# A change to a kernel

A Trainium2 kernel in Tile for eight cores. Each change is traced through the code before it is run; then its result is given, and at the end why.

## The inputs

From the reference program:

~~~python
kernel_name = 'mk_xattn_ffn_d1_seqx_r8_073fe8'
~~~

The reference program's inputs, by name, type and shape, before any split over the cores:

~~~text
x: bfloat16 [8, 128, 256]
ctx_512: bfloat16 [8, 128, 64]
L0_xattn_Wq: bfloat16 [256, 256]
L0_xattn_Wkv_expand: bfloat16 [512, 64]
L0_xattn_Wout: bfloat16 [256, 256]
L0_ffn_gate_weight: bfloat16 [8, 256]
L0_ffn_gate_lora_A: bfloat16 [16, 256]
L0_ffn_gate_lora_B: bfloat16 [8, 16]
L0_ffn_gate_up_proj: bfloat16 [8, 256, 256]
L0_ffn_down_proj: bfloat16 [8, 128, 256]
L0_ffn_gup_lora_A: bfloat16 [8, 16, 256]
L0_ffn_gup_lora_B: bfloat16 [8, 256, 16]
L0_ffn_down_lora_A: bfloat16 [8, 16, 128]
L0_ffn_down_lora_B: bfloat16 [8, 256, 16]
~~~

## The kernel

This version passes the check below.

~~~python
from contextlib import ExitStack
import concourse.tile as tile
from concourse import mybir
from concourse.libnrt import (
    PhysicalAddress,
    get_dma_mask_from_physical,
    logical_to_physical_core_id,
)
BF = mybir.dt.bfloat16
F32 = mybir.dt.float32
U32 = mybir.dt.uint32
ALU = mybir.AluOpType
ACTF = mybir.ActivationFunctionType
AX = mybir.AxisListType
NEG = -1.0e30
def input_shard_spec():
    ax = ("core_a", "core_b", "hbm")
    return {"x": (ax, None, None), "ctx_512": (ax, None, None)}
def kernel(tc, ins, outs):
    nc = tc.nc
    out = outs[0]
    V, S, G, T = nc.vector, nc.scalar, nc.gpsimd, nc.tensor
    with ExitStack() as stack:
        sb = stack.enter_context(tc.sbuf_pool(name="sb", bufs=1))
        ps = stack.enter_context(tc.psum_pool(name="ps", bufs=1))
        def st(shape, dt=BF, name=None):
            return sb.tile(shape, dt, name=name, tag=name)
        def bank(name, tag, dt=F32):
            return ps.tile([128, 512 if dt == F32 else 1024], dt, name=name, tag=tag)
        def mm(o, l, r, start=False):
            T.matmul(o, lhsT=l, rhs=r, start=start, stop=True, skip_group_check=True)
        def evac(eng, o, i):
            if eng is S:
                S.copy(o, i)
            else:
                eng.tensor_copy(o, i)
        x_sb = st([128, 256], name="x_sb")
        ctx_sb = st([128, 64], name="ctx_sb")
        wq_sb = st([128, 2, 256], name="wq_sb")
        wkv_sb = st([128, 4, 64], name="wkv_sb")
        wout_sb = st([128, 2, 256], name="wout_sb")
        gw_sb = st([8, 256], name="gw_sb")
        gA_sb = st([16, 256], name="gA_sb")
        gBT_sb = st([16, 8], name="gBT_sb")
        gup_sb = st([128, 2, 8, 256], name="gup_sb")
        down_sb = st([128, 8, 256], name="down_sb")
        uA_sb = st([128, 256], name="uA_sb")
        uB_sb = st([128, 2, 8, 16], name="uB_sb")
        dA_sb = st([128, 128], name="dA_sb")
        dB_sb = st([128, 2, 8, 16], name="dB_sb")
        mine = st([128, 256], name="mine")
        every = st([128, 7, 256], name="every")
        ident = st([128, 128], name="ident")
        maskS = st([128, 128], name="maskS")
        maskT = st([128, 128], name="maskT")
        cmat = st([128, 2, 256], name="cmat")
        o256 = st([128, 128], name="o256")
        msk = st([128, 2], F32, name="msk")
        msk2 = st([128, 2], F32, name="msk2")
        iota8 = st([128, 2, 8], F32, name="iota8")
        mhalf = st([128, 1], F32, name="mhalf")
        eps = st([128, 1], F32, name="eps")
        vE = st([128, 16, 17], name="vE")
        dAp = st([128, 1152], name="dAp")
        ENG = mybir.EngineType
        with tc.manual_schedule():
            def ld(o, i, slow=False):
                nc.sync.dma_start(out=o, in_=i, allow_slow_non_contiguous=slow)
            ld(x_sb[:], ins["x"][0])
            S.dma_start(out=wkv_sb[:].rearrange("p c l -> p (c l)"), in_=ins["L0_xattn_Wkv_expand"][:, :].rearrange("(p c) l -> p (c l)", p=128))
            S.dma_start(out=ctx_sb[:], in_=ins["ctx_512"][0])
            ld(wq_sb[:], ins["L0_xattn_Wq"][:, :].rearrange("(c p) h -> p c h", p=128))
            ld(wout_sb[:], ins["L0_xattn_Wout"][:, :].rearrange("(c p) h -> p c h", p=128))
            ld(uA_sb[:], ins["L0_ffn_gup_lora_A"][:, :, :].rearrange("e r h -> (e r) h"))
            ld(dA_sb[:], ins["L0_ffn_down_lora_A"][:, :, :].rearrange("e r i -> (e r) i"))
            for c in range(2):
                ld(uB_sb[:, c], ins["L0_ffn_gup_lora_B"][:, c * 128:(c + 1) * 128, :].rearrange("e p r -> p e r"), slow=True)
            for c in range(2):
                ld(dB_sb[:, c], ins["L0_ffn_down_lora_B"][:, c * 128:(c + 1) * 128, :].rearrange("e p r -> p e r"), slow=True)
            ld(down_sb[:, 6:8], ins["L0_ffn_down_proj"][6:8].rearrange("e i h -> i e h"))
            for hc in range(2):
                ld(gup_sb[:, hc], ins["L0_ffn_gate_up_proj"][:, hc * 128:(hc + 1) * 128, :].rearrange("e p o -> p e o"))
            ld(down_sb[:, 0:6], ins["L0_ffn_down_proj"][0:6].rearrange("e i h -> i e h"))
            S.preload_act_table_set("natural_log_exp_and_others")
            wz = st([128, 128], name="wz")
            V.memset(wz[:], 0.0)
            V.memset(ident[:], 1.0)
            V.memset(maskS[:], 0.0)
            V.memset(maskT[:], 0.0)
            G.affine_select(out=ident[:], in_=ident[:], pattern=[[-1, 128]], compare_op=ALU.is_equal, fill=0.0, base=0, channel_multiplier=1)
            G.affine_select(out=maskS[:], in_=maskS[:], pattern=[[-1, 128]], compare_op=ALU.is_ge, fill=NEG, base=0, channel_multiplier=1)
            G.affine_select(out=maskT[:], in_=maskT[:], pattern=[[1, 128]], compare_op=ALU.is_ge, fill=NEG, base=0, channel_multiplier=-1)
            V.memset(eps[:], 1e-5)
            V.memset(mhalf[:], -0.5)
            V.memset(vE[:, :, 16:17], 1.0)
            V.memset(o256[:], 1.0 / 256.0)
            for e2 in range(2):
                V.tensor_reduce(out=msk[:, e2:e2 + 1], in_=ident[:].rearrange("p (b e d) -> p e b d", e=2, d=16)[:, e2], axis=AX.XY, op=ALU.add)
            V.memset(cmat[:], -1.0 / 256.0)
            V.tensor_scalar_mul(msk2[:], msk[:], 2.0)
            G.dma_start(out=gw_sb[:], in_=ins["L0_ffn_gate_weight"][:, :])
            G.dma_start(out=gA_sb[:], in_=ins["L0_ffn_gate_lora_A"][:, :])
            G.dma_start(out=gBT_sb[:], in_=ins["L0_ffn_gate_lora_B"][:, :].rearrange("e r -> r e"), allow_slow_non_contiguous=True)
            G.iota(iota8[:], pattern=[[0, 2], [1, 8]], base=0, channel_multiplier=0, allow_small_or_imprecise_dtypes=True)
            G.affine_select(out=cmat[:], in_=cmat[:], pattern=[[128, 2], [-1, 256]], compare_op=ALU.not_equal, fill=255.0 / 256.0, base=0, channel_multiplier=1)
            G.memset(every[:].bitcast(F32), 0.0)
            gB2 = st([16, 8], name="gB2")
            G.tensor_scalar(out=gB2[:], in0=gBT_sb[:], scalar1=2.0, scalar2=None, op0=ALU.mult)
            cstack = ExitStack()
            cc = cstack.enter_context(tc.collective(replica_groups=[list(range(8))], shared_outs=[every[:]], sems=1))
            bc4 = lambda t: t[:].unsqueeze(1).to_broadcast([128, 4, 128])
            pS, pT = {}, {}
            def warm(o, n):
                for _ in range(n):
                    mm(o, ident[:], ident[:])
            for j in range(3):
                pS[j] = bank(f"pS{j}", f"s{j}")
                mm(pS[j][:], ident[:], bc4(maskS), start=True)
            pw = bank("p_warm", "s3")
            mm(pw[:, 0:64], wz[:], wz[:, 0:64], start=True)
            bs1 = st([128, 6], F32, name="bs1")
            mv1 = st([128, 2], F32, name="mv1")
            lv1 = st([128, 1], F32, name="lv1")
            rs1 = st([128, 1], F32, name="rs1")
            nmean = st([128, 1], name="nmean")
            pmean = st([128, 1], name="pmean")
            ctxT = st([64, 128], name="ctxT")
            WkT = st([64, 256], name="WkT")
            WvT = st([64, 256], name="WvT")
            WqT = st([128, 2, 256], name="WqT")
            xcT = st([128, 256], name="xcT")
            rsh = st([128, 2], name="rsh")
            V.bn_stats(out=bs1[:], in_=x_sb[:])
            V.bn_aggr(out=mv1[:], in_=bs1[:])
            S.activation(out=lv1[:], in_=mv1[:, 1:2], func=ACTF.Ln, bias=eps[:])
            S.activation(out=rs1[:], in_=lv1[:], func=ACTF.Exp, scale=-0.5)
            V.tensor_scalar_mul(nmean[:], mv1[:, 0:1], -1.0)
            p_x = bank("p_x", "t0")
            for hc in range(2):
                mm(p_x[:, hc * 128:(hc + 1) * 128], x_sb[:, hc * 128:(hc + 1) * 128], ident[:], start=(hc == 0))
            p_kv = bank("p_kv", "m1", BF)
            for c in range(4):
                T.transpose(p_kv[0:64, c * 64:c * 64 + 64], wkv_sb[0:64, c], ident[0:64, 0:64])
            T.transpose(p_kv[0:64, 512:640], ctx_sb[:], ident[:])
            p_wq = [bank("p_wq0", "t1", BF), bank("p_wq1", "s3", BF)]
            def wqT(hc):
                for oc in range(2):
                    T.transpose(p_wq[hc][:, oc * 128:(oc + 1) * 128], wq_sb[:, oc, hc * 128:(hc + 1) * 128], ident[:])
            wqT(0)
            for hc in range(2):
                mm(p_x[:, hc * 128:(hc + 1) * 128], nmean[:].to_broadcast([128, 128]), ident[:])
            wqT(1)
            wv = lambda o: p_kv[0:64, o:o + 256].rearrange("p (c n) -> p n c", c=4)
            for a in range(2):
                evac(V, WkT[:, a * 128:(a + 1) * 128].rearrange("q (r n c) -> q r n c", r=4, n=8, c=4), wv(0).rearrange("q (r a n) c -> q a r n c", r=4, a=2)[:, a])
            evac(V, ctxT[:], p_kv[0:64, 512:640])
            V.tensor_copy(rsh[:, 0:1], rs1[:])
            V.tensor_tensor(out=rsh[:, 1:2], in0=rs1[:], in1=rsh[:, 0:1], op=ALU.subtract)
            evac(S, xcT[:], p_x[:, 0:256])
            for hc in range(2):
                evac(V, WqT[:, hc].rearrange("p (a r x) -> p a r x", a=2, r=4), p_wq[hc][:, 0:256].rearrange("p (r a x) -> p a r x", r=4, a=2))
            pk = bank("p_k", "m0")
            for a in range(2):
                mm(pk[:, a * 128:(a + 1) * 128], WkT[:, a * 128:(a + 1) * 128], ctxT[:], start=(a == 0))
            kM = st([128, 2, 2, 128], name="kM")
            pkv = pk[:, 0:256].rearrange("p (a k) -> p a k", a=2)
            for e2 in range(2):
                S.activation(out=kM[:, :, e2], in_=pkv, func=ACTF.Copy, scale=msk[:, e2:e2 + 1])
            pq = bank("p_q", "t1")
            for i in range(2):
                mm(pq[:, 256:384], rsh[:, i:i + 1].to_broadcast([128, 128]), ident[:], start=(i == 0))
            for hc in range(2):
                for a in range(2):
                    mm(pq[:, a * 128:(a + 1) * 128], WqT[:, hc, a * 128:(a + 1) * 128], xcT[:, hc * 128:(hc + 1) * 128])
            V.tensor_scalar_mul(pmean[:], nmean[:], -1.0)
            rsB = st([128, 128], F32, name="rsB")
            evac(V, rsB[:], pq[:, 256:384])
            qT = st([128, 2, 128], name="qT")
            V.tensor_tensor(out=qT[:], in0=pq[:, 0:256].rearrange("p (a t) -> p a t", a=2), in1=rsB[:].unsqueeze(1).to_broadcast([128, 2, 128]), op=ALU.mult)
            for c in range(4):
                T.transpose(p_kv[0:64, 256 + c * 64:320 + c * 64], wkv_sb[64:128, c], ident[64:128, 64:128])
            evac(S, WvT[:].rearrange("q (n c) -> q n c", c=4), wv(256))
            def t_mask(j, tag):
                pT[j] = bank(f"pT{j}", tag)
                mm(pT[j][:], ident[:], bc4(maskT), start=True)
            pS[3] = bank("pS3", "s3")
            mm(pS[3][:], ident[:], bc4(maskS), start=True)
            for a in range(2):
                for j in range(4):
                    mm(pS[j][:, a * 256:(a + 1) * 256], qT[32 * j:32 * j + 32, a], kM[32 * j:32 * j + 32, a].rearrange("p e k -> p (e k)"))
            negm = st([128, 4, 4], name="negm")
            pj = {}
            def red(j):
                V.tensor_reduce(out=negm[:, j], in_=pS[j][:].rearrange("p (c k) -> p c k", c=4), axis=AX.X, op=ALU.max, negate=True)
            def madd_exp(j):
                for c in range(4):
                    mm(pT[j][:, c * 128:(c + 1) * 128], negm[:, j, c:c + 1].to_broadcast([128, 128]), ident[:])
                pj[j] = st([128, 4, 128], name=f"P{j}")
                S.activation(out=pj[j][:].rearrange("p c k -> p (c k)"), in_=pT[j][:], func=ACTF.Exp, scale=0.25)
            oN = st([128, 16, 16], name="oN")
            rcp = st([128, 16], F32, name="rcp")
            pO = {}
            def pvmm(j):
                if j % 2 == 0:
                    pO[j // 2] = bank(f"pO{j // 2}", ("t1", "m0")[j // 2])
                for c in range(4):
                    h = 4 * (j % 2) + c
                    mm(pO[j // 2][:, h * 17:(h + 1) * 17], pj[j][:, c], vE[:, 4 * j + c], start=(h == 0))
            def norm(i, mid=lambda: None):
                pOv = pO[i][:, 0:136].rearrange("p (h d) -> p h d", d=17)
                V.reciprocal(rcp[:, 8 * i:8 * i + 8], pOv[:, :, 16])
                mid()
                V.tensor_tensor(out=oN[:, 8 * i:8 * i + 8], in0=pOv[:, :, 0:16], in1=rcp[:, 8 * i:8 * i + 8].unsqueeze(2).to_broadcast([128, 8, 16]), op=ALU.mult)
            red(0)
            red(1)
            for j, t in enumerate(("t0", "m0", "t1", "m1")):
                t_mask(j, t)
            for a in range(2):
                for e2 in range(2):
                    for j in range(4):
                        c = a * 2 + e2
                        mm(pT[j][:, c * 128:(c + 1) * 128], kM[32 * j:32 * j + 32, a, e2], qT[32 * j:32 * j + 32, a])
            gF = st([128, 2, 8], F32, name="gF")
            gC = st([128, 2, 8], F32, name="gC")
            ghl = st([128, 2, 2, 8], name="ghl")
            gT = st([128, 2, 2, 8], name="gT")
            Wg2 = st([128, 2, 9], name="Wg2")
            p_v = bank("p_v", "s0")
            p_g = p_v[:, 400:512]
            for hc in range(2):
                mm(p_g[:, hc * 8:hc * 8 + 8], gw_sb[:, hc * 128:(hc + 1) * 128], ident[0:8, 0:8], start=(hc == 0))
                mm(p_g[:, hc * 8:hc * 8 + 8], gA_sb[:, hc * 128:(hc + 1) * 128], gB2[:])
            evac(S, gF[:].rearrange("p a e -> p (a e)"), p_g[:, 0:16])
            evac(G, ghl[:, 0], gF[:])
            G.tensor_tensor(out=ghl[:, 1], in0=gF[:], in1=ghl[:, 0], op=ALU.subtract)
            G.memset(dAp[:], 0.0)
            madd_exp(0)
            mm(p_v[:, 0:256], ctxT[:], WvT[:])
            madd_exp(1)
            red(2)
            WoC = st([128, 2, 256], name="WoC")
            p_wc = bank("p_wc", "s1")
            for a in range(2):
                for oc in range(2):
                    mm(p_wc[:, a * 256:(a + 1) * 256], wout_sb[:, oc, a * 128:(a + 1) * 128], cmat[:, oc], start=(a == 0 and oc == 0))
            madd_exp(2)
            red(3)
            for i in range(2):
                for hc in range(2):
                    mm(p_g[:, 32:40], o256[:], ghl[:, i, hc])
            madd_exp(3)
            dAm = st([128, 2, 128], name="dAm")
            V.tensor_tensor(out=gC[:], in0=gF[:], in1=p_g[:, 32:40].unsqueeze(1).to_broadcast([128, 2, 8]), op=ALU.subtract)
            evac(V, vE[:, :, 0:16], p_v[:, 0:256].rearrange("p (h d) -> p h d", d=16))
            evac(G, gT[:, 0], gC[:])
            G.tensor_tensor(out=gT[:, 1], in0=gC[:], in1=gT[:, 0], op=ALU.subtract)
            for e2 in range(2):
                G.tensor_scalar(out=dAm[:, e2], in0=dA_sb[:], scalar1=msk[:, e2:e2 + 1], scalar2=None, op0=ALU.mult)
            evac(V, WoC[:].rearrange("p a b -> p (a b)"), p_wc[:])
            pvmm(0)
            pvmm(1)
            norm(0)
            dB2 = st([128, 256], name="dB2")
            uB2 = st([128, 2, 256], name="uB2")
            uAT = st([128, 2, 128], name="uAT")
            p_l = bank("p_l", "s2", BF)
            for c in range(2):
                T.transpose(p_l[:, c * 128:128 + c * 128], dB_sb[:, c].rearrange("p e r -> p (e r)"), ident[:])
                T.transpose(p_l[:, 256 + c * 128:384 + c * 128], uB_sb[:, c].rearrange("p e r -> p (e r)"), ident[:])
            S.activation(out=dB2[:], in_=p_l[:, 0:256], func=ACTF.Copy, scale=2.0)
            def uB(eng, e2):
                if eng is S:
                    S.activation(out=uB2[:, e2], in_=p_l[:, 256:512], func=ACTF.Copy, scale=msk2[:, e2:e2 + 1])
                else:
                    V.tensor_scalar(out=uB2[:, e2], in0=p_l[:, 256:512], scalar1=msk2[:, e2:e2 + 1], scalar2=None, op0=ALU.mult)
            uB(S, 0)
            S.preload_act_table_set("silu_and_others")
            pvmm(2)
            px2 = bank("px2", "t0")
            for hc in range(2):
                o = px2[:, hc * 128:(hc + 1) * 128]
                mm(o, x_sb[:, hc * 128:(hc + 1) * 128], ident[:], start=(hc == 0))
                mm(o, nmean[:].to_broadcast([128, 128]), ident[:])
            px = bank("px", "s3")
            mm(px[:, 0:256], ident[:], x_sb[:], start=True)
            pvmm(3)
            pot = [bank("p_oT0", "s0", BF), bank("p_oT1", "s1", BF)]
            oT = st([128, 2, 128], name="oT")
            def oTt(a):
                T.transpose(pot[a][:, 0:128], oN[:, 8 * a:8 * a + 8].rearrange("p h d -> p (h d)"), ident[:])
            def oTe(a):
                evac(V, oT[:, a], pot[a][:, 0:128])
            oTt(0)
            norm(1, lambda: oTe(0))
            mm(px[:, 0:256], ident[:], nmean[:].to_broadcast([128, 256]))
            mm(px[:, 264:265], ident[:], pmean[:])
            for hc in range(2):
                for i in range(2):
                    mm(px[:, 256:264], xcT[:, hc * 128:(hc + 1) * 128], gT[:, i, hc])
            Dm = st([128, 2, 256], name="Dm")
            p_d = bank("p_d", "m1")
            mm(p_d[:], ident[:], down_sb[:, 6:8].rearrange("p e h -> p (e h)"), start=True)
            for e2 in range(2):
                mm(p_d[:, e2 * 256:(e2 + 1) * 256], dAm[96:128, e2], dB2[96:128])
            oTt(1)
            def x2mm(a):
                for hc in range(2):
                    mm(px2[:, hc * 128:(hc + 1) * 128], WoC[:, a, hc * 128:(hc + 1) * 128], oT[:, a])
                mm(px[:, 0:256], oT[:, a], WoC[:, a])
            x2mm(0)
            p_g2 = pot[0][:].bitcast(F32)[:, 400:512]
            for a in range(2):
                for oc in range(2):
                    w = wout_sb[:, oc, a * 128:(a + 1) * 128]
                    mm(p_g2[:, a * 9:a * 9 + 8], w, gT[:, 0, oc], start=(a == 0 and oc == 0))
                    mm(p_g2[:, a * 9 + 8:a * 9 + 9], w, o256[:, 0:1])
            oTe(1)
            evac(V, Wg2[:].rearrange("p a e -> p (a e)"), p_g2[:, 0:18])
            x2mm(1)
            for a in range(2):
                mm(px[:, 256:265], oT[:, a], Wg2[:, a])
            for c in range(2):
                T.transpose(p_l[:, 640 + c * 128:768 + c * 128], uA_sb[:, c * 128:(c + 1) * 128], ident[:])
            T.transpose(p_l[:, 512:640], dA_sb[:], ident[:])
            uB(V, 1)
            evac(V, uAT[:].rearrange("p a b -> p (a b)"), p_l[:, 640:896])
            x2T = st([128, 2, 128], name="x2T")
            evac(S, x2T[:].rearrange("p a b -> p (a b)"), px2[:, 0:256])
            evac(S, Dm[:].rearrange("p e h -> p (e h)"), p_d[:])
            bs2 = st([128, 6], F32, name="bs2")
            mv2 = st([128, 2], F32, name="mv2")
            ve2 = st([128, 1], F32, name="ve2")
            rs2 = st([128, 1], F32, name="rs2")
            mx = st([128, 8], F32, name="mx")
            ix = st([128, 8], U32, name="ix")
            ixf = st([128, 2], F32, name="ixf")
            dz = st([128, 1], F32, name="dz")
            th = st([128, 1], F32, name="th")
            m12 = st([128, 2, 8], F32, name="m12")
            msum = st([128, 8], F32, name="msum")
            mdif = st([128, 8], F32, name="mdif")
            wt = st([128, 8], F32, name="wt")
            mean2 = st([128, 1], F32, name="mean2")
            V.bn_stats(out=bs2[:], in_=px[:, 0:256])
            V.max(out=mx[:], in_=px[:, 256:264])
            V.bn_aggr(out=mv2[:], in_=bs2[:])
            V.tensor_scalar_add(ve2[:], mv2[:, 1:2], 1e-5)
            G.tensor_tensor(out=rs2[:], in0=ve2[:], in1=mhalf[:], op=ALU.pow)
            V.max_index(out=ix[:], in_max=mx[:], in_values=px[:, 256:264])
            V.tensor_scalar(out=dz[:], in0=mx[:, 0:1], scalar1=mx[:, 1:2], scalar2=0.5, op0=ALU.subtract, op1=ALU.mult)
            V.tensor_copy(ixf[:], ix[:, 0:2])
            V.tensor_copy(dAp[:].rearrange("p (e x) -> p e x", x=144)[:, :, 0:16], p_l[:, 512:640].rearrange("p (e r) -> p e r", r=16))
            V.tensor_tensor(out=m12[:], in0=iota8[:], in1=ixf[:].unsqueeze(2).to_broadcast([128, 2, 8]), op=ALU.is_equal)
            V.tensor_copy(mean2[:], px[:, 264:265])
            V.tensor_tensor(out=msum[:], in0=m12[:, 0], in1=m12[:, 1], op=ALU.add)
            V.tensor_tensor(out=mdif[:], in0=m12[:, 0], in1=m12[:, 1], op=ALU.subtract)
            V.tensor_scalar(out=msum[:], in0=msum[:], scalar1=rs2[:], scalar2=0.5, op0=ALU.mult, op1=ALU.mult)
            V.tensor_scalar(out=mdif[:], in0=mdif[:], scalar1=rs2[:], scalar2=0.5, op0=ALU.mult, op1=ALU.mult)
            pm = px2[:, 256:384]
            for hc in range(2):
                mm(pm, uAT[:, hc], x2T[:, hc], start=(hc == 0))
            mT = st([128, 128], name="mT")
            evac(S, mT[:], pm)
            pgs = [bank(f"pg{q}", t) for q, t in enumerate(("s0", "s1", "t1", "m1"))]
            def gup(q, hc, start=False):
                mm(pgs[q][:], x2T[:, hc], gup_sb[:, hc, 2 * q:2 * q + 2].rearrange("p e o -> p (e o)"), start=start)
            gup(0, 0, True)
            gup(0, 1)
            for q in range(4):
                mm(pgs[q][:], mT[32 * q:32 * q + 32], uB2[32 * q:32 * q + 32].rearrange("p e o -> p (e o)"), start=(q >= 1))
            for q in (1, 2, 3):
                for hc in range(2):
                    gup(q, hc)
            sg, hw, ph, hT = {}, {}, {}, {}
            pz = bank("pz", "m0")
            def silu(q):
                sg[q] = st([128, 2, 128], name=f"sg{q}")
                S.activation(out=sg[q][:], in_=pgs[q][:].rearrange("p (e c i) -> p e c i", e=2, c=2)[:, :, 0], func=ACTF.Silu, scale=rs2[:])
            def gate(q):
                hw[q] = st([128, 2, 128], name=f"hw{q}")
                ph[q] = bank(f"ph{q}", ("s2", "t0", "s0", "s1")[q], BF)
                for e2 in range(2):
                    e = 2 * q + e2
                    V.scalar_tensor_tensor(out=hw[q][:, e2], in0=sg[q][:, e2], scalar=wt[:, e:e + 1], in1=pgs[q][:, e2 * 256 + 128:e2 * 256 + 256], op0=ALU.mult, op1=ALU.mult)
                    T.transpose(ph[q][:, e2 * 128:(e2 + 1) * 128], hw[q][:, e2], ident[:])
            def hTe(q):
                hT[q] = st([128, 2, 128], name=f"hT{q}")
                evac(S, hT[q][:].rearrange("p e t -> p (e t)"), ph[q][:, 0:256])
            def down(q):
                for e2 in range(2):
                    e = 2 * q + e2
                    if q < 3:
                        mm(pz[:, 0:128], dAp[:, e * 128:(e + 1) * 128], hT[q][:, e2], start=(e == 0))
                for e2 in range(2):
                    mm(px[:, 0:256], hT[q][:, e2], down_sb[:, 2 * q + e2] if q < 3 else Dm[:, e2])
            S.activation(out=th[:], in_=dz[:], func=ACTF.Tanh, scale=rs2[:])
            silu(0)
            V.scalar_tensor_tensor(out=wt[:], in0=mdif[:], scalar=th[:], in1=msum[:], op0=ALU.mult, op1=ALU.add)
            silu(1)
            gate(0)
            silu(2)
            gate(1)
            silu(3)
            hTe(0)
            gate(2)
            hTe(1)
            down(0)
            hTe(2)
            gate(3)
            down(1)
            hTe(3)
            down(2)
            zT = st([128, 128], name="zT")
            evac(V, zT[:], pz[:, 0:128])
            down(3)
            mm(px[:, 0:256], zT[:], dB2[:])
            V.tensor_scalar(out=mine[:], in0=px[:, 0:256], scalar1=mean2[:], scalar2=None, op0=ALU.add)
            n_in = 0
            for arm in tc.SwitchCoreId([mybir.EngineType.Pool], n=128):
                rank = arm.logical % 8
                dst = logical_to_physical_core_id(arm.logical - rank, arm.node_id_4)
                if rank:
                    cc.remote_dma(every[:, rank - 1], mine[:], remote_sem=cc.sems[0], pid=dst % 8, routing_id=PhysicalAddress.from_phys(dst).rid, dma_engine_mask=get_dma_mask_from_physical(arm.pa.phys, dst))
                else:
                    n = 0
                    for r in range(1, 8):
                        src = logical_to_physical_core_id(arm.logical + r, arm.node_id_4)
                        n += bin(get_dma_mask_from_physical(src, dst)).count("1")
                    cc.wait_entry_barrier(synchronizes=[every[:]])
                    cc.wait_inc(cc.sems[0], n, acquire=[every[:]])
            cstack.close()
        nc.sync.dma_start(out=out[0], in_=mine[:])
        nc.sync.dma_start(out=out[1:8].rearrange("r p f -> p r f"), in_=every[:])
~~~

## The check

Each version is built for the chip and then run in the instruction-level simulator with its race detector on. The run must end, and the outputs must be finite and agree with the reference within bounds. A version can fail by a data race, a semaphore race, a deadlock, NaN or inf, wrong values, a read of memory that it has not written, or a refusal by the build. The simulator fills memory that was never written with NaN and refuses most reads of bytes that still belong to an earlier tile. Tile gives a tile its slot at its first write; tiles of one tag take their slots in the order in which the code first writes them, while other ready work may be reordered; a deadlock over slots is found when the kernel is built. The race detector takes semaphore waits and drains, with what follows from them, as order. Queue order serves between TensorE's matmuls and transposes, except in the row-tile case below; on another engine it does not order a compute instruction's write after an earlier compute instruction's read, whatever the distance. It also counts as data races, when nothing orders them, two engines on one PSUM bank and 32-partition quadrant, reads included; two matmuls from different row tiles of one tiling mode into one bank and quadrant; and two Pool instructions in which different Q7 cores both read or both write the same 16 partitions, the cores being counted from each operand's start partition. A wait on an engine's compute instruction covers its earlier compute instructions. Most reads of SBUF or PSUM bytes last written under another tensor's name are refused, padding included.

## Change 1, to the kernel above

~~~diff
--- before.py
+++ after.py
@@ -67,9 +67,9 @@
             def ld(o, i, slow=False):
                 nc.sync.dma_start(out=o, in_=i, allow_slow_non_contiguous=slow)
             ld(x_sb[:], ins["x"][0])
-            S.dma_start(out=wkv_sb[:].rearrange("p c l -> p (c l)"), in_=ins["L0_xattn_Wkv_expand"][:, :].rearrange("(p c) l -> p (c l)", p=128))
-            S.dma_start(out=ctx_sb[:], in_=ins["ctx_512"][0])
-            ld(wq_sb[:], ins["L0_xattn_Wq"][:, :].rearrange("(c p) h -> p c h", p=128))
+            nc.sync.dma_start(out=wkv_sb[:].rearrange("p c l -> p (c l)"), in_=ins["L0_xattn_Wkv_expand"][:, :].rearrange("(p c) l -> p (c l)", p=128))
+            nc.sync.dma_start(out=ctx_sb[:], in_=ins["ctx_512"][0])
+            G.dma_start(out=wq_sb[:], in_=ins["L0_xattn_Wq"][:, :].rearrange("(c p) h -> p c h", p=128))
             ld(wout_sb[:], ins["L0_xattn_Wout"][:, :].rearrange("(c p) h -> p c h", p=128))
             ld(uA_sb[:], ins["L0_ffn_gup_lora_A"][:, :, :].rearrange("e r h -> (e r) h"))
             ld(dA_sb[:], ins["L0_ffn_down_lora_A"][:, :, :].rearrange("e r i -> (e r) i"))
@@ -112,12 +112,13 @@
             pS, pT = {}, {}
             def warm(o, n):
                 for _ in range(n):
-                    mm(o, ident[:], ident[:])
-            for j in range(3):
+                    mm(o, ident[:], ident[:], start=True)
+            def s_mask(j):
                 pS[j] = bank(f"pS{j}", f"s{j}")
                 mm(pS[j][:], ident[:], bc4(maskS), start=True)
-            pw = bank("p_warm", "s3")
-            mm(pw[:, 0:64], wz[:], wz[:, 0:64], start=True)
+            s_mask(0)
+            s_mask(1)
+            pw = bank("p_warm", "s2")
             bs1 = st([128, 6], F32, name="bs1")
             mv1 = st([128, 2], F32, name="mv1")
             lv1 = st([128, 1], F32, name="lv1")
@@ -139,9 +140,9 @@
             for hc in range(2):
                 mm(p_x[:, hc * 128:(hc + 1) * 128], x_sb[:, hc * 128:(hc + 1) * 128], ident[:], start=(hc == 0))
             p_kv = bank("p_kv", "m1", BF)
+            warm(pw[:, 0:128], 1)
             for c in range(4):
                 T.transpose(p_kv[0:64, c * 64:c * 64 + 64], wkv_sb[0:64, c], ident[0:64, 0:64])
-            T.transpose(p_kv[0:64, 512:640], ctx_sb[:], ident[:])
             p_wq = [bank("p_wq0", "t1", BF), bank("p_wq1", "s3", BF)]
             def wqT(hc):
                 for oc in range(2):
@@ -149,16 +150,22 @@
             wqT(0)
             for hc in range(2):
                 mm(p_x[:, hc * 128:(hc + 1) * 128], nmean[:].to_broadcast([128, 128]), ident[:])
+            T.transpose(p_wq[0][0:64, 512:640], ctx_sb[:], ident[:])
             wqT(1)
             wv = lambda o: p_kv[0:64, o:o + 256].rearrange("p (c n) -> p n c", c=4)
             for a in range(2):
-                evac(V, WkT[:, a * 128:(a + 1) * 128].rearrange("q (r n c) -> q r n c", r=4, n=8, c=4), wv(0).rearrange("q (r a n) c -> q a r n c", r=4, a=2)[:, a])
-            evac(V, ctxT[:], p_kv[0:64, 512:640])
+                evac(S, WkT[:, a * 128:(a + 1) * 128].rearrange("q (r n c) -> q r n c", r=4, n=8, c=4), wv(0).rearrange("q (r a n) c -> q a r n c", r=4, a=2)[:, a])
+            def wqTe(hc):
+                evac(V, WqT[:, hc].rearrange("p (a r x) -> p a r x", a=2, r=4), p_wq[hc][:, 0:256].rearrange("p (r a x) -> p a r x", r=4, a=2))
             V.tensor_copy(rsh[:, 0:1], rs1[:])
             V.tensor_tensor(out=rsh[:, 1:2], in0=rs1[:], in1=rsh[:, 0:1], op=ALU.subtract)
+            p_rs = p_kv[:].bitcast(F32)[:, 384:512]
+            for i in range(2):
+                mm(p_rs, rsh[:, i:i + 1].to_broadcast([128, 128]), ident[:], start=(i == 0))
+            wqTe(0)
+            evac(V, ctxT[:], p_wq[0][0:64, 512:640])
             evac(S, xcT[:], p_x[:, 0:256])
-            for hc in range(2):
-                evac(V, WqT[:, hc].rearrange("p (a r x) -> p a r x", a=2, r=4), p_wq[hc][:, 0:256].rearrange("p (r a x) -> p a r x", r=4, a=2))
+            wqTe(1)
             pk = bank("p_k", "m0")
             for a in range(2):
                 mm(pk[:, a * 128:(a + 1) * 128], WkT[:, a * 128:(a + 1) * 128], ctxT[:], start=(a == 0))
@@ -167,24 +174,19 @@
             for e2 in range(2):
                 S.activation(out=kM[:, :, e2], in_=pkv, func=ACTF.Copy, scale=msk[:, e2:e2 + 1])
             pq = bank("p_q", "t1")
-            for i in range(2):
-                mm(pq[:, 256:384], rsh[:, i:i + 1].to_broadcast([128, 128]), ident[:], start=(i == 0))
             for hc in range(2):
                 for a in range(2):
-                    mm(pq[:, a * 128:(a + 1) * 128], WqT[:, hc, a * 128:(a + 1) * 128], xcT[:, hc * 128:(hc + 1) * 128])
+                    mm(pq[:, a * 128:(a + 1) * 128], WqT[:, hc, a * 128:(a + 1) * 128], xcT[:, hc * 128:(hc + 1) * 128], start=(a == 0 and hc == 0))
             V.tensor_scalar_mul(pmean[:], nmean[:], -1.0)
             rsB = st([128, 128], F32, name="rsB")
-            evac(V, rsB[:], pq[:, 256:384])
+            evac(V, rsB[:], p_rs)
             qT = st([128, 2, 128], name="qT")
             V.tensor_tensor(out=qT[:], in0=pq[:, 0:256].rearrange("p (a t) -> p a t", a=2), in1=rsB[:].unsqueeze(1).to_broadcast([128, 2, 128]), op=ALU.mult)
-            for c in range(4):
-                T.transpose(p_kv[0:64, 256 + c * 64:320 + c * 64], wkv_sb[64:128, c], ident[64:128, 64:128])
-            evac(S, WvT[:].rearrange("q (n c) -> q n c", c=4), wv(256))
             def t_mask(j, tag):
                 pT[j] = bank(f"pT{j}", tag)
                 mm(pT[j][:], ident[:], bc4(maskT), start=True)
-            pS[3] = bank("pS3", "s3")
-            mm(pS[3][:], ident[:], bc4(maskS), start=True)
+            s_mask(2)
+            s_mask(3)
             for a in range(2):
                 for j in range(4):
                     mm(pS[j][:, a * 256:(a + 1) * 256], qT[32 * j:32 * j + 32, a], kM[32 * j:32 * j + 32, a].rearrange("p e k -> p (e k)"))
@@ -213,6 +215,9 @@
                 V.tensor_tensor(out=oN[:, 8 * i:8 * i + 8], in0=pOv[:, :, 0:16], in1=rcp[:, 8 * i:8 * i + 8].unsqueeze(2).to_broadcast([128, 8, 16]), op=ALU.mult)
             red(0)
             red(1)
+            for c in range(4):
+                T.transpose(p_kv[0:64, 256 + c * 64:320 + c * 64], wkv_sb[64:128, c], ident[64:128, 64:128])
+            evac(S, WvT[:].rearrange("q (n c) -> q n c", c=4), wv(256))
             for j, t in enumerate(("t0", "m0", "t1", "m1")):
                 t_mask(j, t)
             for a in range(2):
@@ -294,9 +299,6 @@
             norm(1, lambda: oTe(0))
             mm(px[:, 0:256], ident[:], nmean[:].to_broadcast([128, 256]))
             mm(px[:, 264:265], ident[:], pmean[:])
-            for hc in range(2):
-                for i in range(2):
-                    mm(px[:, 256:264], xcT[:, hc * 128:(hc + 1) * 128], gT[:, i, hc])
             Dm = st([128, 2, 256], name="Dm")
             p_d = bank("p_d", "m1")
             mm(p_d[:], ident[:], down_sb[:, 6:8].rearrange("p e h -> p (e h)"), start=True)
@@ -314,9 +316,16 @@
                     w = wout_sb[:, oc, a * 128:(a + 1) * 128]
                     mm(p_g2[:, a * 9:a * 9 + 8], w, gT[:, 0, oc], start=(a == 0 and oc == 0))
                     mm(p_g2[:, a * 9 + 8:a * 9 + 9], w, o256[:, 0:1])
+            for hc in range(2):
+                T.transpose(pot[0][:, 256 + hc * 128:384 + hc * 128], x_sb[:, hc * 128:(hc + 1) * 128], ident[:])
             oTe(1)
+            xT = st([128, 256], name="xT")
+            evac(V, xT[:], pot[0][:, 256:512])
             evac(V, Wg2[:].rearrange("p a e -> p (a e)"), p_g2[:, 0:18])
             x2mm(1)
+            for hc in range(2):
+                for i in range(2):
+                    mm(px[:, 256:264], xT[:, hc * 128:(hc + 1) * 128], gT[:, i, hc])
             for a in range(2):
                 mm(px[:, 256:265], oT[:, a], Wg2[:, a])
             for c in range(2):
~~~

### Trace

1. Hunks in order.
- Loads: `wkv_sb` and `ctx_sb` move from the ScalarE queue to `nc.sync`; `wq_sb` moves from sync to GpSimd.
- `warm` gains `start=True`; the loop becomes `s_mask(j)`, called for 0 and 1. `p_warm` moves from tag s3 to s2, and the `wz` matmul goes.
- One `warm(pw[:, 0:128], 1)` is added; the ctx transpose leaves `p_kv`.
- The ctx transpose lands in `p_wq[0][0:64, 512:640]` (t1); the WkT evacuation moves to S; `wqTe` is split; `p_rs` (a float view of `p_kv`, m1) receives the rstd broadcast.
- `pq` loses columns 256:384 and gains its own start; `rsB` reads `p_rs`; `s_mask(2)` and `s_mask(3)` come late.
- The second wkv transposes and the WvT evacuation move after `red(1)`.
- The router product uses a new `xT`, transposed into `pot[0]` columns 256:512, and moves after `x2mm(1)`.

2. Loads. Destinations, shapes and sources are unchanged. A plain copy without a cast or transpose may be issued by sync or by GpSimd, and Tile makes each consumer wait on the DMA's semaphore. Does any consumer rely on the old queue? The first readers are T.transpose of `wkv_sb`, `ctx_sb` and `wq_sb`, all tracked as tile accesses. Nothing else hangs on the queue.

3. Tags by first write. s0: pS0, p_v, p_oT0, pg0 or later. s2: p_warm, pS2, p_l, ph0. s3: p_wq1, pS3, px. t1: p_wq0, p_q, pT2, pO0, pg2. m1: p_kv, pT3, p_d, pg3. The code writes each in that order. p_warm has one write and no reader, so pS2 needs only that PE matmul. `pw[:, 0:128]` is 128 columns from `ident` by `ident`, a legal shape. `wz` is still memset and now has no reader, which leaves no unwritten read.

4. pS3 waits on p_wq1. p_wq1's only reader is `wqTe(1)` on V, issued before `pq`. V reaches it after the rsh pair, `wqTe(0)` and the ctxT copy. Those need rs1 (S), p_wq0 and the ctx transpose, all ahead on PE. Could PE be stuck at p_rs first? p_rs needs `rsh` (V, ahead of `wqTe(0)`) and the WkT copies (S, needing only the first four transposes). The chain has no cycle.

5. The p_wq0 bank. `wqT(0)` writes bf16 columns 0:256 on 128 partitions; ctx writes 512:640 on partitions 0:64 from a [128,64] input, giving [64,128]. Both are disjoint and even in length. ctxT reads exactly [0:64, 512:640]. p_q takes t1 only after `wqTe(0)` and the ctxT copy. pk, which precedes pq, reads WkT (from S) and ctxT (from V). Written before read in both cases.

6. The p_kv bank. It holds 1024 bf16 columns, or 512 floats. p_rs is floats 384:512, bytes 1536:2048. K transposes use bytes 0:512 on partitions 0:64; V transposes use 512:1024. No overlap. Does the p_rs matmul collide with S reading WkT in the same bank? The matmul comes after both S copies in code, and Tile serializes two engines on one bank within a tensor, so PE waits. `start=(i == 0)` clears bits and not data; i=1 adds on set bits. No transpose into that bank falls between them, so the hi and lo parts sum.

7. The S copy's operand: `wv(0)` split to q r n c is a partition dim and three free dims, with strides 16, 1 and 64 elements, read as bf16 from PSUM. The PSUM rules of the Trainium skill allow ScalarE reads of any dtype at element alignment, and the output is SBUF bf16. Legal.

8. The late V transposes into p_kv. They take rows 64:128 and write the quadrants that the first four, rows 0:64, wrote. Is that a row-tile conflict left to queue order? First four, then S copies wait on them, p_rs waits on S, `evac(V, rsB[:], p_rs)` waits on p_rs, and the late transposes wait on V for the bank. Semaphores order the pair. The neighbouring row-tiled pS matmuls go to s0 to s3, not m1. The WvT copy then frees m1 for pT3, whose mask matmul is later in code.

9. pq by hand. hc=0,a=0: start, columns 0:128 overwritten. hc=0,a=1: bits clear, 128:256 overwritten. hc=1,a=0 and a=1: bits set, both add. qT reads 0:256 only. Correct; the removed rsh matmuls had carried the earlier start, and this new start replaces them.

10. pS2 and pS3. Each mask matmul starts its bank before the four row-tiled groups; every j has its own bank, so row tiles never share one. red(2) and red(3) follow as before. p_l takes s2 after red(2).

11. pot[0]. oTt(0) uses bf16 0:128 (bytes 0:256); x transposes use bytes 512:1024; p_g2 uses floats 400:418, bytes 1600:1672. Disjoint. A bf16 transpose clears the bank's bits. Does that hurt p_g2? All eight p_g2 matmuls stand before the x transposes, and clearing leaves data, so Wg2 reads finished sums. V's oTe(0) read is before the p_g2 matmuls and tracked. The oTe(1) read is of pot[1], another bank. xT and Wg2 are read on V after the PE writes, and pg0 takes s0 only after both.

12. The router columns of px. `px[:, 0:256]` with start cleared the bank; 264 is written by pmean. Columns 256:264 now get their first matmul after x2mm(1): bits are clear, it overwrites, and the next three add. Then `px[:, 256:265]` adds Wg2. In x2mm only columns 0:256 are written, so nothing touches 256:264 first. Bits are per quadrant and column, so column 264's early write does not set them. The later Max read on V waits.

13. Is uncentred x equivalent in the router? gC is gF less its hidden-dimension mean, so its column sums are near zero; gT holds it as hi plus lo in bf16. x·gC equals (x − mean)·gC up to tiny residue times a small mean. xT is an exact bf16 transpose, whereas xcT was rounded after subtraction. Top-2 choice should not suffer. xcT still feeds pq centred, as attention needs.

14. Space. xT adds 512 bytes per partition; the large tiles, gup_sb 8 KiB, down_sb 4 KiB and every 3.5 KiB, leave the 208 KiB budget distant. PSUM stays at eight banks.

15. Weighing. No cycle, unordered access, stray start or unwritten read was found. The riskiest new access is the p_rs accumulation in the bank that S reads for WkT; its position after those copies, with Tile's bank tracking, closes it, and the rsB evacuation orders the late row-64 transposes. The algebra of step 13 carries a small residual doubt. The forecast is a pass.

Verdict before the run: it passes the check (chance of passing: 87 in 100).

### Result

The version passed the check.

## Why change 1 passed

A near version read memory that it had not written, or went out of bounds:

~~~text
concourse.bass_interp.WorkerFailure: Worker process crashed during simulation: 1 (exit code 1), 2 (exit code 1), 3 (exit code 1), 4 (exit code 1), 5 (exit code 1), 6 (exit code 1), 7 (exit code 1), 8 (exit code 1)
Worker 1 raised RuntimeError: Attempt to read data for sbuf tensor rsh_195 (id: 47) accessed memory that's uninitialized
(The other workers' errors are in this exception's `raised`, and on stderr.)
~~~

From that version to this one:

~~~diff
--- before.py
+++ after.py
@@ -151,9 +151,6 @@
             for hc in range(2):
                 mm(p_x[:, hc * 128:(hc + 1) * 128], nmean[:].to_broadcast([128, 128]), ident[:])
-            T.transpose(p_kv[0:64, 512:640], ctx_sb[:], ident[:])
+            T.transpose(p_wq[0][0:64, 512:640], ctx_sb[:], ident[:])
             wqT(1)
-            p_rs = p_kv[:].bitcast(F32)[:, 384:512]
-            for i in range(2):
-                mm(p_rs, rsh[:, i:i + 1].to_broadcast([128, 128]), ident[:], start=(i == 0))
             wv = lambda o: p_kv[0:64, o:o + 256].rearrange("p (c n) -> p n c", c=4)
             for a in range(2):
@@ -163,6 +160,9 @@
             V.tensor_copy(rsh[:, 0:1], rs1[:])
             V.tensor_tensor(out=rsh[:, 1:2], in0=rs1[:], in1=rsh[:, 0:1], op=ALU.subtract)
+            p_rs = p_kv[:].bitcast(F32)[:, 384:512]
+            for i in range(2):
+                mm(p_rs, rsh[:, i:i + 1].to_broadcast([128, 128]), ident[:], start=(i == 0))
             wqTe(0)
-            evac(V, ctxT[:], p_kv[0:64, 512:640])
+            evac(V, ctxT[:], p_wq[0][0:64, 512:640])
             evac(S, xcT[:], p_x[:, 0:256])
             wqTe(1)
~~~

The easiest place to break is the new early use of `rsh`. Its reader on TensorE is `mm(p_rs, rsh[:, i:i + 1].to_broadcast([128, 128]), ident[:], start=(i == 0))`. Its only writers are `V.tensor_copy(rsh[:, 0:1], rs1[:])` for column 0 and the `ALU.subtract` line for column 1.

In the passing version both writes precede the two matmuls in the code, so Tile records a read-after-write dependence and TensorE waits for VectorE.

In the near version the matmuls stand right after `wqT(1)`, above both writes. Nothing earlier writes `rsh`, so no dependence on a writer exists, and the simulator reports "sbuf tensor rsh_195" as "uninitialized". The message names the tensor; these matmuls are the only reads of it placed before its writes.

The deciding rule is that dependences follow the order in which the code traces accesses, so a write placed below a read cannot feed it. That comes from how Tile tracks accesses; the refusal of unwritten memory comes from the check and the message.

The near diff also moves the ctx transpose out of `p_kv`; the message does not concern it, and no run of that move alone is shown.

On a chip. No chip run of this version is shown, and a pass in the simulator leaves that open.

The trace in hindsight. The forecast was right. Step 4 holds the deciding fact, "p_rs needs `rsh` (V, ahead of `wqTe(0)`)", but uses it only to rule out a cycle. No step asks outright whether both `rsh` columns are written before the matmuls read them, and step 15 names the shared bank as the riskiest place instead.

The byte ranges in steps 6 and 11 recount correctly: `p_rs` at 1536:2048, `p_g2` at 1600:1672.

The pass settles, for the simulator, the doubts of step 13 about the uncentred router product and of step 8 about the late transposes.

To carry over. When matmuls are moved earlier to fill a gap, check for each operand column that its writing line still stands above the moved read in the code, since Tile takes dependences from that order.
